# A change to a kernel

A Trainium2 kernel in raw Bass. Each change is traced through the code before it is run; then its result is given, and at the end why.

## The inputs

From the reference program:

~~~python
kernel_name = 'mk_seq_postln_d1_jaxref_r4_b9217c'
_drawn_inputs = setup_inputs
def setup_inputs(seed: int=0):
    np.random.seed(seed)
    _w = jnp.asarray
    def _L0_attn_setup():
        import jax, jax.numpy as jnp
        import numpy as np
        B, S, D = (2, 512, 1024)
        NH, NKV = (32, 8)
        HD = D // NH
        NREP = NH // NKV
        SCALE = HD ** (-0.5)
        key = jax.random.key(seed)
        kx, kq, kk, kv, ko = jax.random.split(key, 5)
        s = 0.02
        return {'x': jax.random.normal(kx, (B, S, D), dtype=jnp.float32), 'wq': jax.random.normal(kq, (D, NH * HD), dtype=jnp.float32) * s, 'wk': jax.random.normal(kk, (D, NKV * HD), dtype=jnp.float32) * s, 'wv': jax.random.normal(kv, (D, NKV * HD), dtype=jnp.float32) * s, 'wo': jax.random.normal(ko, (NH * HD, D), dtype=jnp.float32) * s}
    _L0_attn_in = _L0_attn_setup()
    def _L0_ffn_setup():
        import jax, jax.numpy as jnp
        import numpy as np
        B, S, IN, OUT = (4, 512, 1024, 1024)
        E, K, R = (8, 2, 16)
        CAP_FACTOR = 3.0
        ALPHA = 1.0 / R
        LN_EPS = 1e-05
        key = jax.random.key(seed)
        ks = jax.random.split(key, 6)
        return {'x': jax.random.normal(ks[0], (B, S, IN), dtype=jnp.float32), 'weight': jax.random.normal(ks[1], (OUT, IN), dtype=jnp.float32) * 0.02, 'lora_A': jax.random.normal(ks[2], (E, IN, R), dtype=jnp.float32) / np.sqrt(R), 'lora_B': jax.random.normal(ks[3], (E, R, OUT), dtype=jnp.float32) * 0.02, 'gw1': jax.random.normal(ks[4], (4 * E, IN), dtype=jnp.float32) * 0.02, 'gb1': jnp.zeros((4 * E,), dtype=jnp.float32), 'ln_gamma': jnp.ones((4 * E,), dtype=jnp.float32), 'ln_beta': jnp.zeros((4 * E,), dtype=jnp.float32), 'gw2': jax.random.normal(ks[5], (E, 4 * E), dtype=jnp.float32) * 0.02, 'gb2': jnp.zeros((E,), dtype=jnp.float32)}
    _L0_ffn_in = _L0_ffn_setup()
    _d = {'L0_attn_x': _L0_attn_in['x'], 'L0_attn_wq': _L0_attn_in['wq'], 'L0_attn_wk': _L0_attn_in['wk'], 'L0_attn_wv': _L0_attn_in['wv'], 'L0_attn_wo': _L0_attn_in['wo'], 'L0_ffn_weight': _L0_ffn_in['weight'], 'L0_ffn_lora_A': _L0_ffn_in['lora_A'], 'L0_ffn_lora_B': _L0_ffn_in['lora_B'], 'L0_ffn_gw1': _L0_ffn_in['gw1'], 'L0_ffn_gb1': _L0_ffn_in['gb1'], 'L0_ffn_ln_gamma': _L0_ffn_in['ln_gamma'], 'L0_ffn_ln_beta': _L0_ffn_in['ln_beta'], 'L0_ffn_gw2': _L0_ffn_in['gw2'], 'L0_ffn_gb2': _L0_ffn_in['gb2']}
    _x0 = _d['L0_attn_x']
    _d['L0_attn_x'] = jax.random.normal(jax.random.fold_in(jax.random.key(seed), 1), (2, 2048, 1024), dtype=_x0.dtype)
    del _x0
    return _d
def setup_inputs(seed=0):
    import zlib
    import numpy as np
    out = dict(_drawn_inputs(seed))
    spreads = {'L0_ffn_gb1': (0.0, 0.8),
     'L0_ffn_ln_gamma': (1.0, 0.6),
     'L0_ffn_ln_beta': (0.0, 0.8),
     'L0_ffn_gb2': (0.0, 0.369)}
    factors = {'L0_attn_wq': 5.303,
     'L0_attn_wk': 5.276,
     'L0_ffn_lora_A': 3.626,
     'L0_ffn_lora_B': 3.624,
     'L0_ffn_gw1': 4.077,
     'L0_ffn_gw2': 4.125}
    for name, (base, spread) in spreads.items():
        noise = np.random.default_rng([zlib.crc32(name.encode()), seed]).standard_normal(out[name].shape)
        drawn = base * np.exp(spread * noise) if base else spread * noise
        out[name] = jnp.asarray(drawn.astype(out[name].dtype))
    for name, factor in factors.items():
        out[name] = (out[name] * factor).astype(out[name].dtype)
    return out
~~~

## The kernel

This version passes the check below. Parts that the changes do not touch are left out, as marked.

~~~python
import concourse.bass as bass
from concourse import mybir
from collections import namedtuple
from contextlib import ExitStack
import numpy as np
F32 = mybir.dt.float32
F32R = mybir.dt.float32r
BF16 = mybir.dt.bfloat16
I32 = mybir.dt.int32
U32 = mybir.dt.uint32
ALU = mybir.AluOpType
ACT = mybir.ActivationFunctionType
AX = mybir.AxisListType
P = 128
BANK = 512
B, S, D = 2, 2048, 1024
N = B * S
NH, NKV, HD = 32, 8, 32
REP = NH // NKV
KC = D // P
SCALE = HD ** -0.5
NEG = -1e30
E, R, TOPK = 8, 16, 2
GH = 4 * E
CAPACITY = int(3.0 * N / E)
LN_EPS = 1e-5
def make_identity(pool, ident, sem):
    pool.memset(ident[:, :], 0.0).then_inc(sem, 1)
    pool.wait_ge(sem, 1)
    pool.affine_select(out=ident[:, :], in_=ident[:, :], compare_op=ALU.not_equal, fill=1.0,
                       base=0, pattern=[[-1, P]], channel_multiplier=1).then_inc(sem, 1)
def matmul3(pe, out, lhs_hi, lhs_lo, rhs_hi, rhs_lo, first, last):
# ... lines 33 to 39 stand in the diff
    KV = NKV * HD
    WC = D + 2 * KV
    QG, KG, VG = D // P, KV // P, SUB
    G = QG + KG + VG
    GB = 7
    WB = 3
    T_AT = 4
    assert G % GB == 0 and G % 2 == 0
# ... lines 48 to 62 stand in the diff
        w_lo_done = sem("p1_w_lo_done")
        x_in = [sem(f"p1_x_in{k}") for k in range(KC)]
        xT_hi_done = sem("p1_xT_hi_done")
        xT_lo_done = sem("p1_xT_lo_done")
        group_done = sem("p1_group_done")
        out_hi_done = sem("p1_out_hi_done")
        evacuated = sem("p1_evacuated")
        stored = [sem(f"p1_stored{i}") for i in range(2)]
        HALF = (QG + KG) // 2 * 32 + VG // 2 * 16
# ... lines 72 to 80 stand in the diff
                if k >= WB:
                    sp.wait_ge(w_lo_done, k - WB + 1)
                rows = slice(k * P, (k + 1) * P)
# ... lines 84 to 90 stand in the diff
                    if g < QG + KG:
                        hi, lo, r = (q_hi, q_lo, g) if g < QG else (k_hi, k_lo, g - QG)
                        rows = slice(r * P, (r + 1) * P)
                        sp.dma_start(hi[rows, cols], out_hi[:, g % 2, :].bitcast(F32)).then_inc(stored[g % 2], 16)
                        sp.dma_start(lo[rows, cols], out_lo[:, g % 2, :].bitcast(F32)).then_inc(stored[g % 2], 16)
                    else:
                        s = g - QG - KG
                        sp.dma_start(v_d[:, :, bass.ds(t * SUB + s, 1), :].rearrange("g p t d -> p g (t d)"),
                                     v_out[:, g % 2, :].rearrange("p (g d) -> p g d", d=HD)
                                     ).then_inc(stored[g % 2], 16)
# ... lines 101 to 106 stand in the diff
            for k in range(KC):
                sp.wait_ge(xT_lo_done, k + 1)
                load_x(1, k)
            tile(0)
            with sp.Fori(0, NT // 2 - 2) as i:
                tile(2 * i + 1)
# ... lines 113 to 123 stand in the diff
                    cols = slice(g * P, (g + 1) * P)
                    return matmul3(pe, bank[:, :], w_hi[:, k, cols], w_lo[:, k, cols],
                                   xh[:, k, :], xl[:, k, :], k == 0, k == KC - 1)
# ... lines 127 to 139 stand in the diff
                for g in range(GB):
                    done = product(0, g, k)
                    if k == KC - 1:
                        done.then_inc(group_done, 1)
            tile(0, 0, begin=GB)
# ... lines 145 to 153 stand in the diff
            def tile(t, par, last=False):
                for g in range(G):
                    if g < QG + KG:
                        act.wait_ge(stored[g % 2], stored_before(t, g))
                        act.wait_ge(group_done, t * G + g + 1)
                        act.activation(out_hi[:, g % 2, :], acc[g % GB][:, :], ACT.Copy).then_inc(out_hi_done, 1)
                    if T_AT <= g < T_AT + KC and not last:
                        split_x(t + 1, 1 - par, g - T_AT)
            for k in range(KC):
                split_x(0, 0, k)
                act.wait_ge(w_in[k % WB], 48 * (k // WB + 1))
                act.activation(w_hi[:, k, :], w_raw[:, k % WB, :], ACT.Copy).then_inc(w_hi_done, 1)
            tile(0, 0)
            with act.Fori(0, NT // 2 - 1) as i:
# ... lines 168 to 175 stand in the diff
                                  ALU.subtract).then_inc(xT_lo_done, 1)
            def tile(t, par, last=False):
                for g in range(G):
                    bank = acc[g % GB]
                    if g < QG + KG:
                        dve.wait_ge(out_hi_done, t * (QG + KG) + g + 1)
                        dve.tensor_tensor(out_lo[:, g % 2, :], bank[:, :], out_hi[:, g % 2, :].bitcast(F32),
                                          ALU.subtract).then_inc(evacuated, 1)
                    else:
                        dve.wait_ge(stored[g % 2], stored_before(t, g))
                        dve.wait_ge(group_done, t * G + g + 1)
# ... lines 187 to 192 stand in the diff
                dve.tensor_tensor(w_lo[:, k, :], w_raw[:, k % WB, :], w_hi[:, k, :].bitcast(F32),
                                  ALU.subtract).then_inc(w_lo_done, 1)
            tile(0, 0)
            with dve.Fori(0, NT // 2 - 1) as i:
# ... lines 197 to 207 stand in the diff
            self.den0 = until_split.enter_context(nc.sbuf_tensor("p3_den0", [P, S // 4], F32))
        self.a_lo0 = sb("p3_a_lo0", [P, KC, P], F32R)
        with ExitStack() as until_last_chunks:
            tmp = lambda name, shape, dt=F32: until_last_chunks.enter_context(nc.sbuf_tensor(name, shape, dt))
            self.q_st0 = tmp("p2_q_st0", [P, S // BANK, REP, BANK], F32R)
            self.k_st0 = tmp("p2_k_st0", [P, S], F32R)
            self.v0 = tmp("p2_v0", [P, S // P, HD])
            self.q_st1 = tmp("p2_q_st1", [P, S // BANK, REP, BANK], F32R)
        with ExitStack() as after_wo:
            tmp = lambda name, shape, dt=F32: after_wo.enter_context(nc.sbuf_tensor(name, shape, dt))
# ... lines 218 to 251 left out
    def vector(self, dve):
        def split_wo(n):
            dve.wait_ge(self.wo_in[n], 16)
            dve.tensor_copy(self.wo_hi[:, n, :], self.wo_raw[n][:, :]).then_inc(self.wo_hi_done, 1)
            dve.wait_ge(self.wo_hi_done, n + 1)
            dve.tensor_tensor(self.wo_lo[:, n, :], self.wo_raw[n][:, :], self.wo_hi[:, n, :].bitcast(F32), ALU.subtract
                              ).then_inc(self.wo_lo_done, 1)
        dve.wait_ge(self.den_in[0], 64)
        dve.reciprocal(self.den0[:, :], self.den0[:, :]).then_inc(self.rec_done[0], 1)
        for n in range(4):
            split_wo(n)
        dve.wait_ge(self.a_in, 16 * (1 + REP))
        dve.tensor_tensor(self.a_raw[:, :, :], self.a_raw[:, :, :], self.recip[:, :, :], ALU.mult).then_inc(self.a_done, 1)
        for n in range(4, KC):
            split_wo(n)
        dve.wait_ge(self.a_done, 1)
        dve.tensor_copy(self.a_hi0[:, :, :], self.a_raw[:, :, :]).then_inc(self.a_hi_done, 1)
# ... lines 269 to 275 stand in the diff
    CK = 512
    NK = S // CK
    SUB = CK // P
    NT = S // P
    ROWS = 3 * HD
    STEPS = [(c, t) for c in range(NC) for t in range(2 * c + 2)]
    NS = len(STEPS)
# ... lines 283 to 292 left out
    PB = 22
# ... lines 294 to 316 left out
    ITEMS = []
# ... lines 318 to 320 left out
    NI = len(ITEMS)
    def item_heads(i):
        return SUB // key_tiles(*(ITEMS[i][k] for k in (1, 3, 4)))
    def item_keys(i):
        return P * key_tiles(*(ITEMS[i][k] for k in (1, 3, 4)))
    def item_width(i):
        return CK if ITEMS[i][0] == "maxrow" else item_heads(i) * item_keys(i)
    def items_read(i):
        return sum(item[0] == "score" for item in ITEMS[:i + 1])
# ... lines 330 to 336 stand in the diff
            for i in range(i0, i1):
                out[s0 + (i - i0) * (s1 - s0) // (i1 - i0)].append((i // NI, i % NI))
        return out
    STEADY = place([(0, AHEAD), (NS, NI + AHEAD)])
    OPENING = place([(0, FIRST_AHEAD)] + [(FIRST_STEP[2 * c] - 2, ROW_AT[c] + 1) for c in range(1, NK)]
                    + [(NS, NI + AHEAD)])
    CLOSING = [[(ahead, i) for ahead, i in items if not ahead] for items in STEADY]
    QM = 3
    bank_of = lambda i: i % QM
    bank_user = lambda i: i - QM if i >= QM else max(x for x in range(NI) if x % QM == i) - NI
# ... lines 347 to 350 left out
    def at_least(engine, semaphore, value):
        if value > 0:
            engine.wait_ge(semaphore, value)
    ctx = ExitStack()
    with ctx:
# ... lines 356 to 380 stand in the diff
        m_in = [[sem(f"p2_m_in{i}_{c}") for c in range(NK)] for i in range(2)]
        item_done = sem("p2_item_done")
        item_read = sem("p2_item_read")
        neg_done = sem("p2_neg_done")
        max_done = sem("p2_max_done")
        scored = sem("p2_scored")
        exp_done = sem("p2_exp_done")
        slot_done = sem("p2_slot_done")
        added = sem("p2_added")
# ... lines 390 to 392 left out
        def over(engine):
            engine.wait_ge(slot_done, NG * NSL)
            engine.wait_ge(chunk_done, (NG - 1) * NCHUNK + LAST_SUMS.chunks[NC])
            engine.wait_ge(o_read, NG * NC)
            for i in range(2):
                engine.wait_ge(o_stored[i], 16 * NG * NC)
        def banks_read(pe):
# ... lines 400 to 426 stand in the diff
                sp.dma_start(aT_d[bass.ds(g * P, P), cols], o_raw[c % 2][:, 0:CQ]).then_inc(o_stored[c % 2], 16)
                sp.dma_start(den_d[bass.ds(g * REP, REP), cols], o_raw[c % 2][0:P:HD, CQ:2 * CQ]
                             ).then_inc(o_stored[c % 2], 16)
            def group(n, par, placed, load=True, more=True, last=False):
                b, g = batch_head(n)
                b1, g1 = batch_head(n + 1)
                b2, g2 = batch_head(n + 2)
# ... lines 434 to 455 left out
                for _, what, c in sorted(events):
# ... lines 457 to 462 left out
                    elif what == "reciprocals":
                        opening.send_reciprocals(sp)
                    elif what == "load wo":
                        if c > 1:
                            sp.wait_ge(scored, n * NS + FIRST_STEP[2 * (c // 2)])
                        opening.load_wo(sp, c)
                    elif what == "next rows":
# ... lines 470 to 500 stand in the diff
            group(NG - 2, 0, STEADY, load=False)
# ... lines 502 to 507 stand in the diff
            pool.memset(mask_k[:, :], 0.0).then_inc(ident_done, 1)
            pool.wait_ge(ident_done, 4)
            pool.tensor_copy(ident_bf[:, :], ident[:, :]).then_inc(consts_done, 1)
            pool.affine_select(out=mask_q[:, :], in_=mask_q[:, :], compare_op=ALU.is_ge, fill=NEG,
# ... lines 512 to 517 stand in the diff
                    for t in range(1, plan.pooled[c]):
                        s = FIRST_STEP[c] + t
                        pool.wait_ge(exp_done, n * NS + s + 1)
                        if t == 1:
                            at_least(pool, chunk_done, n * NCHUNK + max(0, plan.chunks[c] - 1))
# ... lines 523 to 527 left out
                                               ALU.add).then_inc(added, 1)
            group(0, SUMS)
# ... lines 530 to 564 stand in the diff
                if t == 0 and c % 2 == 0:
                    pe.wait_ge(m_in[par][c // 2], q_loads(n, par) // 3)
                keys, q0, pair = k_st[par][0:ROWS + 1, t * P:(t + 1) * P], (c % 2) * CQ, km[s % 2]
                if t >= 2 * c:
                    first = t - 2 * c
                    for x in range(1, first - 1, -1):
                        four = pair[:, x, :].rearrange("p (h q) -> p h q", h=REP)
                        last = pe.matmul(four, keys, q_st[par][0:ROWS + 1, c // 2, :, q0 + x * P:q0 + (x + 1) * P],
                                         start=True, stop=x > first)
                    last = pe.matmul(four, ident_bf[:, :], mask_k[:, :].unsqueeze(1).to_broadcast([P, REP, P]),
                                     start=False, stop=True)
                else:
                    for x in range(2):
                        two = pair[:, x, :].rearrange("p (h q) -> p h q", h=2)
                        last = pe.matmul(two, keys, q_st[par][0:ROWS + 1, c // 2, 2 * x:2 * x + 2, q0:q0 + CQ],
# ... lines 580 to 586 left out
            def values(n, par, sl, plan):
                c, steps = SLOTS[sl]
                if sl == 0:
                    pe.wait_ge(v_in[par], q_loads(n, par) // 3)
                pe.wait_ge(exp_done, n * NS + steps[-1] + 1)
                if steps[0] == FIRST_STEP[c]:
                    at_least(pe, o_read, n * NC + c)
                for s in steps:
                    t = STEPS[s][1]
                    last = weighted(v[par][:, t, :], probs[(n * NS + s) % PB], 0, offset(s), t == 0)
                    if not plan.on_pool(s):
                        last = weighted(ones[:, :], probs[(n * NS + s) % PB], CQ, offset(s), False)
                last.then_inc(slot_done, 1)
                if t == 2 * c + 1 and plan.pooled[c]:
                    pe.wait_ge(added, n * NADD + plan.adds_before[c + 1])
                    weighted(ones[:, :], psums[c % 2], CQ, 0, False).then_inc(chunk_done, 1)
            def group(n, par, placed, plan=SUMS):
                for sl, (_, steps) in enumerate(SLOTS):
# ... lines 605 to 623 stand in the diff
            values(NG - 1, 1, NSL - 1, LAST_SUMS)
        def scalar(act):
# ... lines 626 to 632 left out
            def negate(m, i):
                c = ITEMS[i][1]
                act.wait_ge(item_done, m * NI + i + 1)
                act.activation(neg_max[c][:, :], qm[bank_of(i)][0:REP * SUB, 0:P], ACT.Copy, scale=-1.0
                               ).then_inc(neg_done, 1)
# ... lines 638 to 667 left out
                    elif started:
                        output(n - 1, NC - 1, SUMS)
# ... lines 670 to 705 stand in the diff
        self.engine, self.semaphore, self.held, self.base, self.n = engine, semaphore, held, 0, 0
    def start(self, base):
        self.base, self.n = base, 0
    def link(self, instruction):
        self.n += 1
        instruction.then_inc(self.semaphore, 1)
        self.engine.wait_ge(self.semaphore, self.base + self.n)
    def hold(self):
        self.engine.sem_inc(self.held, 1)
def feed_forward(nc, sem, opening, over, banks_read, x, aT_d, wT, ag, lora_B, gw2T_in, rows_in, den_d, rec_d, y_d, yTh_d, yTl_d, low_d, out):
    ER = E * R
    AG = ER + GH
    NT = N // P
    HALF = D // 2
    ROWS = 3 * GH + E
    x_t = x.rearrange("b (t p) d -> (b t) p d", p=P)
    out_t = out.rearrange("b (t p) d -> (b t) p d", p=P)
    y_t = y_d.rearrange("(t p) d -> t p d", p=P)
    ctx = ExitStack()
# ... lines 725 to 731 stand in the diff
        experts_i = sb("p3_experts_i", [P, E], I32)
        ag_w = sb("p3_ag_w", [P, KC, 2 * AG], F32R)
# ... lines 734 to 740 stand in the diff
        a_hi = [opening.a_hi0, sb("p3_a_hi1", [P, KC, P], F32R)]
        a_lo = [opening.a_lo0, sb("p3_a_lo1", [P, KC, P], F32R)]
# ... lines 743 to 776 left out
        YB, TB = 4, 3
# ... lines 778 to 793 left out
        ident_done, pool_const = sem("p3_ident_done"), sem("p3_pool_const")
# ... lines 795 to 828 left out
        REC_AT = 7
# ... lines 830 to 1310 left out
def build(nc, xT, wT, ag, gw2T, rows, x, wq, wk, wv, wo, lora_B, out):
    dram = lambda name, shape: nc.dram_tensor(name, shape, F32, kind="Internal").ap()
    q_hi, q_lo = dram("q_hi", [D, N]), dram("q_lo", [D, N])
    k_hi, k_lo = dram("k_hi", [NKV * HD, N]), dram("k_lo", [NKV * HD, N])
    v_d = dram("v", [NKV, P, N // P, HD])
    aT_d = dram("attended_T", [D, N])
    den_d, rec_d = dram("denominators", [NH, N]), dram("reciprocals", [NH, N])
    y_d = dram("y", [N, D])
    yTh_d, yTl_d = dram("yT_hi", [N // P, P, KC, P]), dram("yT_lo", [N // P, P, KC, P])
# ... lines 1320 to 1333 stand in the diff
        def _(pool):
            attention.gpsimd(pool)
# ... lines 1336 to 1349 stand in the diff
_OUT = ((B, S, D), "float32")
def kernel(**inputs):
    import numpy as _np
    import concourse.bacc as _bacc
    from concourse.bass_utils import run_bass_kernel_spmd as _run
    given = {name: _np.asarray(a) for name, a in inputs.items()}
# ... lines 1356 to 1363 left out
    laid.update((name, given[name]) for name in _INS)
    nc = _bacc.Bacc("TRN2", target_bir_lowering=False, num_devices=1)
    arrays, args = {}, []
    for name, a in laid.items():
        a = _np.ascontiguousarray(a)
        arrays[f"in_{name}"] = a
        args.append(nc.dram_tensor(f"in_{name}", a.shape, mybir.dt.from_np(a.dtype), kind="ExternalInput").ap())
    args.append(nc.dram_tensor("out", _OUT[0], mybir.dt.from_np(_np.dtype(_OUT[1])), kind="ExternalOutput").ap())
    build(nc, *args)
    return _run(nc, [arrays], core_ids=[0]).results[0]["out"]
~~~

## The check

Each version is built for the chip and then run in the instruction-level simulator with its race detector on. The run must end, and the outputs must be finite and agree with the reference within bounds. A version can fail by a data race, a semaphore race, a deadlock, NaN or inf, wrong values, a read of memory that it has not written, or a refusal by the build. The simulator fills memory that was never written with NaN and refuses most reads of bytes that still belong to an earlier tile. The race detector takes semaphore waits and drains, with what follows from them, as order. Queue order serves between TensorE's matmuls and transposes, except in the row-tile case below; on another engine it does not order a compute instruction's write after an earlier compute instruction's read, whatever the distance. It also counts as data races, when nothing orders them, two engines on one PSUM bank and 32-partition quadrant, reads included; two matmuls from different row tiles of one tiling mode into one bank and quadrant; and two Pool instructions in which different Q7 cores both read or both write the same 16 partitions, the cores being counted from each operand's start partition. A wait on an engine's compute instruction covers its earlier compute instructions. Most reads of SBUF or PSUM bytes last written under another tensor's name are refused, padding included.

## Change 1, to the kernel above

~~~diff
--- before.py
+++ after.py
@@ -33,7 +33,11 @@
     pe.matmul(out, lhs_hi, rhs_hi, start=first, stop=False)
     pe.matmul(out, lhs_hi, rhs_lo, start=False, stop=False)
     return pe.matmul(out, lhs_lo, rhs_hi, start=False, stop=last)
-def project_qkv(nc, sem, xT, wq, wk, wv, q_hi, q_lo, k_hi, k_lo, v_d):
+Programs = namedtuple("Programs", "sync gpsimd tensor scalar vector")
+Projected = namedtuple("Projected", "weights_split last_tile first_batch_stored all_stored products_done banks_free")
+class Ahead:
+    sync = tensor = vector = None
+def project_qkv(nc, sem, ahead, xT, wq, wk, wv, q_hi, q_lo, k_hi, k_lo, v_d):
     TT = 512
     NT = N // TT
     SUB = TT // P
@@ -48,15 +52,16 @@
     ctx = ExitStack()
     with ctx:
         sb = lambda name, shape, dt: ctx.enter_context(nc.sbuf_tensor(name, shape, dt))
-        w_hi = sb("p1_w_hi", [P, KC, WC], F32R)
-        w_lo = sb("p1_w_lo", [P, KC, WC], F32R)
         w_raw = sb("p1_w_raw", [P, WB, WC], F32)
         x_raw = sb("p1_x_raw", [P, KC, TT], F32)
-        xT_hi = [sb(f"p1_xT_hi{i}", [P, KC, TT], F32R) for i in range(2)]
-        xT_lo = [sb(f"p1_xT_lo{i}", [P, KC, TT], F32R) for i in range(2)]
+        xT_hi, xT_lo = [sb("p1_xT_hi0", [P, KC, TT], F32R)], [sb("p1_xT_lo0", [P, KC, TT], F32R)]
         out_hi = sb("p1_out_hi", [P, 2, TT], F32R)
         out_lo = sb("p1_out_lo", [P, 2, TT], F32R)
         v_out = sb("p1_v_out", [P, 2, KV], F32)
+        xT_hi.append(sb("p1_xT_hi1", [P, KC, TT], F32R))
+        xT_lo.append(sb("p1_xT_lo1", [P, KC, TT], F32R))
+        w_hi = sb("p1_w_hi", [P, KC, WC], F32R)
+        w_lo = sb("p1_w_lo", [P, KC, WC], F32R)
         acc = [ctx.enter_context(nc.psum_tensor(f"p1_acc{i}", [P, BANK], F32)) for i in range(GB)]
         w_in = [sem(f"p1_w_in{i}") for i in range(WB)]
         w_hi_done = sem("p1_w_hi_done")
@@ -72,9 +77,22 @@
         def stored_before(t, g):
             n = g // 2
             return t * HALF + min(n, (QG + KG) // 2) * 32 + max(0, n - (QG + KG) // 2) * 16
-        block = ctx.enter_context(nc.Block())
-        @block.sync
-        def _(sp):
+        def weights_split(engine):
+            engine.wait_ge(w_lo_done, KC)
+        def last_tile(engine):
+            engine.wait_ge(xT_lo_done, NT * KC)
+            engine.wait_ge(group_done, (NT - 1) * G)
+        def first_batch_stored(engine):
+            for i in range(2):
+                engine.wait_ge(stored[i], NT // B * HALF)
+        def all_stored(engine):
+            for i in range(2):
+                engine.wait_ge(stored[i], NT * HALF)
+        def products_done(engine):
+            engine.wait_ge(group_done, NT * G)
+        def banks_free(engine, groups):
+            engine.wait_ge(evacuated, (NT - 1) * G + groups)
+        def sync(sp):
             def load_x(t, k):
                 sp.dma_start(x_raw[:, k, :], xT[k * P:(k + 1) * P, bass.ds(t * TT, TT)]).then_inc(x_in[k], 16)
             def load_w(k):
@@ -84,7 +102,7 @@
                 sp.dma_start(w_raw[:, k % WB, 0:D], wq[rows, :]).then_inc(w_in[k % WB], 16)
                 sp.dma_start(w_raw[:, k % WB, D:D + KV], wk[rows, :]).then_inc(w_in[k % WB], 16)
                 sp.dma_start(w_raw[:, k % WB, D + KV:WC], wv[rows, :]).then_inc(w_in[k % WB], 16)
-            def tile(t, load=True):
+            def tile(t, load=True, last=False):
                 for g in range(G):
                     sp.wait_ge(evacuated, t * G + g + 1)
                     cols = bass.ds(t * TT, TT)
@@ -101,6 +119,8 @@
                     if T_AT < g <= T_AT + KC and load:
                         sp.wait_ge(xT_lo_done, (t + 1) * KC + g - T_AT)
                         load_x(t + 2, g - T_AT - 1)
+                    if last:
+                        ahead.sync(sp, g)
             for k in range(KC):
                 load_x(0, k)
                 load_w(k)
@@ -113,11 +133,8 @@
                 tile(2 * i + 2)
             tile(NT - 3)
             tile(NT - 2, load=False)
-            tile(NT - 1, load=False)
-            for i in range(2):
-                sp.wait_ge(stored[i], NT * HALF)
-        @block.tensor
-        def _(pe):
+            tile(NT - 1, load=False, last=True)
+        def tensor(pe):
             def product(par, g, k):
                 xh, xl, bank = xT_hi[par], xT_lo[par], acc[g % GB]
                 if g < QG + KG:
@@ -127,13 +144,15 @@
                 rows = slice((g - QG - KG) * P, (g - QG - KG + 1) * P)
                 return matmul3(pe, bank[:, 0:KV], xh[:, k, rows], xl[:, k, rows],
                                w_hi[:, k, D + KV:WC], w_lo[:, k, D + KV:WC], k == 0, k == KC - 1)
-            def tile(t, par, begin=0):
+            def tile(t, par, begin=0, last=False):
                 pe.wait_ge(xT_lo_done, (t + 1) * KC)
                 for g in range(begin, G):
                     pe.wait_ge(evacuated, t * G + g + 1 - GB)
                     for k in range(KC):
                         done = product(par, g, k)
                     done.then_inc(group_done, 1)
+                    if last:
+                        ahead.tensor(pe, g)
             for k in range(KC):
                 pe.wait_ge(w_lo_done, k + 1)
                 pe.wait_ge(xT_lo_done, k + 1)
@@ -145,9 +164,8 @@
             with pe.Fori(0, NT // 2 - 1) as i:
                 tile(2 * i + 1, 1)
                 tile(2 * i + 2, 0)
-            tile(NT - 1, 1)
-        @block.scalar
-        def _(act):
+            tile(NT - 1, 1, last=True)
+        def scalar(act):
             def split_x(t, par, k):
                 act.wait_ge(x_in[k], 16 * t + 16)
                 act.activation(xT_hi[par][:, k, :], x_raw[:, k, :], ACT.Copy).then_inc(xT_hi_done, 1)
@@ -168,8 +186,7 @@
                 tile(2 * i + 1, 1)
                 tile(2 * i + 2, 0)
             tile(NT - 1, 1, last=True)
-        @block.vector
-        def _(dve):
+        def vector(dve):
             def split_x(t, par, k):
                 dve.wait_ge(xT_hi_done, t * KC + k + 1)
                 dve.tensor_tensor(xT_lo[par][:, k, :], x_raw[:, k, :], xT_hi[par][:, k, :].bitcast(F32),
@@ -187,6 +204,8 @@
                         dve.tensor_copy(v_out[:, g % 2, :], bank[:, 0:KV]).then_inc(evacuated, 1)
                     if T_AT <= g < T_AT + KC and not last:
                         split_x(t + 1, 1 - par, g - T_AT)
+                    if last:
+                        ahead.vector(dve, g)
             for k in range(KC):
                 split_x(0, 0, k)
                 dve.wait_ge(w_hi_done, k + 1)
@@ -197,11 +216,22 @@
                 tile(2 * i + 1, 1)
                 tile(2 * i + 2, 0)
             tile(NT - 1, 1, last=True)
-Programs = namedtuple("Programs", "sync gpsimd tensor scalar vector")
+        return (Programs(sync, None, tensor, scalar, vector),
+                Projected(weights_split, last_tile, first_batch_stored, all_stored, products_done, banks_free))
 class Opening:
     def __init__(self, nc, sem, ctx, wo, aT_d, den_d, rec_d):
         self.wo, self.aT_d, self.den_d, self.rec_d = wo, aT_d, den_d, rec_d
         sb = lambda name, shape, dt=F32: ctx.enter_context(nc.sbuf_tensor(name, shape, dt))
+        with ExitStack() as until_over:
+            tmp = lambda name, shape, dt=F32: until_over.enter_context(nc.sbuf_tensor(name, shape, dt))
+            NK, SUB = S // BANK, BANK // P
+            self.part_max = [tmp(f"p2_part_max{c}", [P, REP, SUB, c + 1]) for c in range(NK)]
+            self.row_max = [tmp(f"p2_row_max{c}", [P, REP * SUB]) for c in range(NK)]
+            self.neg_max = [tmp(f"p2_neg_max{c}", [REP * SUB, P], F32R) for c in range(NK)]
+            self.ident = tmp("p2_ident", [P, P])
+            self.ident_bf, self.mask_q, self.mask_k = (tmp(f"p2_{n}", [P, P], BF16) for n in ("ident_bf", "mask_q", "mask_k"))
+            self.ones = tmp("p2_ones", [P, HD])
+        self.x_sb0, self.p3_ident = sb("p3_x0", [P, D]), sb("p3_ident", [P, P])
         self.a_raw, self.recip = sb("p3_a_raw", [P, KC, P]), sb("p3_recip", [P, KC, P])
         self.a_hi0 = sb("p3_a_hi0", [P, KC, P], F32R)
         with ExitStack() as until_split:
@@ -269,7 +299,7 @@
         dve.wait_ge(self.a_hi_done, 1)
         dve.tensor_tensor(self.a_lo0[:, :, :], self.a_raw[:, :, :], self.a_hi0[:, :, :].bitcast(F32), ALU.subtract
                           ).then_inc(self.a_lo_done, 1)
-def attend(nc, sem, opening, q_hi, q_lo, k_hi, k_lo, v_d, aT_d, den_d):
+def attend(nc, sem, opening, ahead, projected, q_hi, q_lo, k_hi, k_lo, v_d, aT_d, den_d):
     NG = B * NKV
     CQ = 256
     NC = S // CQ
@@ -330,7 +360,9 @@
     NR = items_read(NI - 1)
     AHEAD = NI // 2
     ROW_AT = [ITEMS.index(("maxrow", c)) for c in range(NK)]
-    FIRST_AHEAD = ROW_AT[0] + 1
+    BETWEEN = {9: 2, 10: 5, 11: 5, 12: 4, 13: 4}
+    FIRST_AHEAD = sum(BETWEEN.values())
+    assert ROW_AT[0] == FIRST_AHEAD - BETWEEN[13] - 1 and FIRST_AHEAD < ROW_AT[1]
     def place(marks):
         out = [[] for _ in range(NS)]
         for (s0, i0), (s1, i1) in zip(marks, marks[1:]):
@@ -356,25 +388,21 @@
         sb = lambda name, shape, dt: ctx.enter_context(nc.sbuf_tensor(name, shape, dt))
         ps = lambda name, shape: ctx.enter_context(nc.psum_tensor(name, shape, F32))
         rest_of_q = sb("p2_rest_of_q", [P, S // P * HD + BANK * REP], F32)
-        ident = sb("p2_ident", [P, P], F32)
-        ident_bf = sb("p2_ident_bf", [P, P], BF16)
-        mask_q = sb("p2_mask_q", [P, P], BF16)
-        mask_k = sb("p2_mask_k", [P, P], BF16)
-        ones = sb("p2_ones", [P, HD], F32)
+        ident, ident_bf, mask_q, mask_k, ones = (opening.ident, opening.ident_bf, opening.mask_q, opening.mask_k,
+                                                 opening.ones)
+        part_max, row_max, neg_max = opening.part_max, opening.row_max, opening.neg_max
         q_st = [opening.q_st0, opening.q_st1]
         k_st = [opening.k_st0, sb("p2_k_st1", [P, S], F32R)]
         v = [opening.v0, sb("p2_v1", [P, NT, HD], F32)]
         probs = [sb(f"p2_probs{i}", [P, REP, CQ], F32) for i in range(PB)]
         psums = [sb(f"p2_psums{i}", [P, REP, CQ], F32) for i in range(2)]
-        part_max = [sb(f"p2_part_max{c}", [P, REP, SUB, c + 1], F32) for c in range(NK)]
-        row_max = [sb(f"p2_row_max{c}", [P, REP * SUB], F32) for c in range(NK)]
-        neg_max = [sb(f"p2_neg_max{c}", [REP * SUB, P], F32R) for c in range(NK)]
         o_raw = [sb(f"p2_o_raw{i}", [P, 2 * CQ], F32) for i in range(2)]
         qm = [ps(f"p2_qm{i}", [P, BANK]) for i in range(QM)]
         km = [ps(f"p2_km{i}", [P, 2, BANK]) for i in range(2)]
         o_ps = ps("p2_o", [P, BANK])
         ident_done = sem("p2_ident_done")
         consts_done = sem("p2_consts_done")
+        ones_done = sem("p2_ones_done")
         q_in = [[sem(f"p2_q_in{i}_{c}") for c in range(NK)] for i in range(2)]
         k_in = [[sem(f"p2_k_in{i}_{c}") for c in range(NK)] for i in range(2)]
         v_in = [sem(f"p2_v_in{i}") for i in range(2)]
@@ -400,27 +428,38 @@
             pe.wait_ge(item_read, NG * NR)
             pe.wait_ge(neg_done, NG * NK)
             pe.wait_ge(o_read, NG * NC)
+        def load_q(sp, b, g, par, c):
+            rows, cols = bass.ds(g * P, P), bass.ds(b * S + c * CK, CK)
+            for at, src in ((0, q_hi), (HD, q_lo), (2 * HD, q_hi)):
+                sp.dma_start(q_st[par][at:at + HD, c, :, :].bitcast(F32),
+                             src[rows, cols].rearrange("(h d) t -> d h t", d=HD)).then_inc(q_in[par][c], 16)
+        def load_k(sp, b, g, par, c):
+            rows, cols = bass.ds(g * HD, HD), bass.ds(b * S + c * CK, CK)
+            for at, src in ((0, k_hi), (HD, k_hi), (2 * HD, k_lo)):
+                sp.dma_start(k_st[par][at:at + HD, c * CK:(c + 1) * CK].bitcast(F32), src[rows, cols]
+                             ).then_inc(k_in[par][c], 16)
+        def load_v(sp, b, g, par):
+            sp.dma_start(v[par][:, :, :],
+                         v_d[bass.ds(g, 1), :, bass.ds(b * NT, NT), :].rearrange("g p t d -> (g p) t d")
+                         ).then_inc(v_in[par], 16)
+        def send_max(sp, m, par, c):
+            sp.wait_ge(neg_done, m * NK + c + 1)
+            sp.dma_start(q_st[par][ROWS:ROWS + 1, c, :, :].bitcast(F32),
+                         neg_max[c][:, :].bitcast(F32)).then_inc(m_in[par][c], 16)
+        def loads_ahead(sp, g):
+            if g == 1:
+                projected.last_tile(sp)
+                projected.first_batch_stored(sp)
+            if 1 <= g <= NK:
+                load_k(sp, 0, 0, 0, g - 1)
+                load_q(sp, 0, 0, 0, g - 1)
+            if g == NK + 1:
+                load_v(sp, 0, 0, 0)
+            if g == 12:
+                send_max(sp, 0, 0, 0)
         def sync(sp):
             def batch_head(n):
                 return n // NKV % B, n % NKV
-            def load_q(b, g, par, c):
-                rows, cols = bass.ds(g * P, P), bass.ds(b * S + c * CK, CK)
-                for at, src in ((0, q_hi), (HD, q_lo), (2 * HD, q_hi)):
-                    sp.dma_start(q_st[par][at:at + HD, c, :, :].bitcast(F32),
-                                 src[rows, cols].rearrange("(h d) t -> d h t", d=HD)).then_inc(q_in[par][c], 16)
-            def load_k(b, g, par, c):
-                rows, cols = bass.ds(g * HD, HD), bass.ds(b * S + c * CK, CK)
-                for at, src in ((0, k_hi), (HD, k_hi), (2 * HD, k_lo)):
-                    sp.dma_start(k_st[par][at:at + HD, c * CK:(c + 1) * CK].bitcast(F32), src[rows, cols]
-                                 ).then_inc(k_in[par][c], 16)
-            def load_v(b, g, par):
-                sp.dma_start(v[par][:, :, :],
-                             v_d[bass.ds(g, 1), :, bass.ds(b * NT, NT), :].rearrange("g p t d -> (g p) t d")
-                             ).then_inc(v_in[par], 16)
-            def send_max(m, par, c):
-                sp.wait_ge(neg_done, m * NK + c + 1)
-                sp.dma_start(q_st[par][ROWS:ROWS + 1, c, :, :].bitcast(F32),
-                             neg_max[c][:, :].bitcast(F32)).then_inc(m_in[par][c], 16)
             def store_o(n, b, g, c):
                 sp.wait_ge(o_read, n * NC + c + 1)
                 cols = bass.ds(b * S + c * CQ, CQ)
@@ -470,31 +509,27 @@
                         opening.load_next_rows(sp)
                     elif what == "load q":
                         sp.wait_ge(scored, n * NS + FIRST_STEP[2 * c + 2])
-                        load_q(b2, g2, par, c)
+                        load_q(sp, b2, g2, par, c)
                     elif what == "load k":
                         sp.wait_ge(scored, n * NS + FIRST_STEP[NC - 1] + SUB * (c + 1))
-                        load_k(b2, g2, par, c)
+                        load_k(sp, b2, g2, par, c)
                     elif what == "load v":
                         sp.wait_ge(slot_done, n * NSL)
-                        load_v(b1, g1, 1 - par)
+                        load_v(sp, b1, g1, 1 - par)
                     elif what == "store o":
                         store_o(n, b, g, c)
                     elif what == "store o before":
                         store_o(n - 1, *before, c)
                     elif what == "max":
-                        send_max(n, par, c)
+                        send_max(sp, n, par, c)
                     else:
-                        send_max(n + 1, 1 - par, c)
+                        send_max(sp, n + 1, 1 - par, c)
+            projected.products_done(sp)
+            projected.all_stored(sp)
             for c in range(NK):
-                load_k(0, 0, 0, c)
-                load_q(0, 0, 0, c)
-                if c == 1:
-                    load_v(0, 0, 0)
-                    send_max(0, 0, 0)
-            for c in range(NK):
-                load_k(0, 1, 1, c)
-                load_q(0, 1, 1, c)
-            load_v(0, 1, 1)
+                load_k(sp, 0, 1, 1, c)
+                load_q(sp, 0, 1, 1, c)
+            load_v(sp, 0, 1, 1)
             group(0, 0, OPENING)
             for n in range(1, NG - 2):
                 group(n, n % 2, STEADY)
@@ -502,6 +537,7 @@
             group(NG - 1, 1, CLOSING, load=False, more=False, last=True)
             store_o(NG - 1, B - 1, NKV - 1, NC - 1)
         def gpsimd(pool):
+            projected.weights_split(pool)
             make_identity(pool, ident, ident_done)
             pool.memset(ones[:, :], 1.0).then_inc(consts_done, 1)
             pool.memset(mask_q[:, :], 0.0).then_inc(ident_done, 1)
@@ -512,6 +548,15 @@
                                base=0, pattern=[[-1, P]], channel_multiplier=1).then_inc(consts_done, 1)
             pool.affine_select(out=mask_k[:, :], in_=mask_k[:, :], compare_op=ALU.is_ge, fill=NEG,
                                base=0, pattern=[[1, P]], channel_multiplier=-1).then_inc(consts_done, 1)
+            pool.wait_ge(consts_done, 4)
+            for i in range(2):
+                if i == 0:
+                    projected.last_tile(pool)
+                else:
+                    pool.wait_ge(ones_done, 1)
+                    projected.products_done(pool)
+                pool.memset(k_st[i][ROWS:ROWS + 1, :].bitcast(F32), 1.0).then_inc(ones_done, 1)
+            pool.wait_ge(ones_done, 2)
             def group(n, plan):
                 for c in range(NC):
                     sums = psums[c % 2]
@@ -530,35 +575,46 @@
             for n in range(1, NG - 1):
                 group(n, SUMS)
             group(NG - 1, LAST_SUMS)
+        def score_item(pe, m, par, i):
+            user = bank_user(i)
+            if ITEMS[user][0] == "maxrow":
+                at_least(pe, neg_done, (m if user >= 0 else m - 1) * NK + ITEMS[user][1] + 1)
+            else:
+                at_least(pe, item_read, (m if user >= 0 else m - 1) * NR + items_read(user % NI))
+            bank = qm[bank_of(i)]
+            if ITEMS[i][0] == "maxrow":
+                c = ITEMS[i][1]
+                pe.wait_ge(max_done, m * NK + c + 1)
+                pe.transpose(bank[0:REP * SUB, 0:P], row_max[c][:, :], ident[:, :]).then_inc(item_done, 1)
+                return
+            _, c, h, sub, j = ITEMS[i]
+            if (h, sub, j) == (0, 0, 0):
+                pe.wait_ge(q_in[par][c], q_loads(m, par))
+                pe.wait_ge(k_in[par][c], q_loads(m, par))
+            keys = item_keys(i)
+            heads = item_heads(i)
+            for x in range(heads):
+                last = pe.matmul(bank[:, x * keys:(x + 1) * keys], q_st[par][0:ROWS, c, h + x, sub * P:(sub + 1) * P],
+                                 k_st[par][0:ROWS, j * CK:j * CK + keys], start=x == 0, stop=j < c)
+            if j == c:
+                diagonal = bank[:, 0:heads * keys].rearrange("p (h k) -> p h k", h=heads)[:, :, keys - P:keys]
+                last = pe.matmul(diagonal, ident_bf[:, :], mask_q[:, :].unsqueeze(1).to_broadcast([P, heads, P]),
+                                 start=False, stop=True)
+            last.then_inc(item_done, 1)
+        def q_loads(m, par):
+            return 24 * (m - par) + 48
+        def items_ahead(pe, g):
+            if g not in BETWEEN:
+                return
+            first = sum(n for at, n in BETWEEN.items() if at < g)
+            if first == 0:
+                pe.wait_ge(ident_done, 2)
+                pe.wait_ge(consts_done, 4)
+            for i in range(first, first + BETWEEN[g]):
+                if i < QM:
+                    projected.banks_free(pe, 8 + i)
+                score_item(pe, 0, 0, i)
         def tensor(pe):
-            def item(m, par, i):
-                user = bank_user(i)
-                if ITEMS[user][0] == "maxrow":
-                    at_least(pe, neg_done, (m if user >= 0 else m - 1) * NK + ITEMS[user][1] + 1)
-                else:
-                    at_least(pe, item_read, (m if user >= 0 else m - 1) * NR + items_read(user % NI))
-                bank = qm[bank_of(i)]
-                if ITEMS[i][0] == "maxrow":
-                    c = ITEMS[i][1]
-                    pe.wait_ge(max_done, m * NK + c + 1)
-                    pe.transpose(bank[0:REP * SUB, 0:P], row_max[c][:, :], ident[:, :]).then_inc(item_done, 1)
-                    return
-                _, c, h, sub, j = ITEMS[i]
-                if (h, sub, j) == (0, 0, 0):
-                    pe.wait_ge(q_in[par][c], q_loads(m, par))
-                    pe.wait_ge(k_in[par][c], q_loads(m, par))
-                keys = item_keys(i)
-                heads = item_heads(i)
-                for x in range(heads):
-                    last = pe.matmul(bank[:, x * keys:(x + 1) * keys], q_st[par][0:ROWS, c, h + x, sub * P:(sub + 1) * P],
-                                     k_st[par][0:ROWS, j * CK:j * CK + keys], start=x == 0, stop=j < c)
-                if j == c:
-                    diagonal = bank[:, 0:heads * keys].rearrange("p (h k) -> p h k", h=heads)[:, :, keys - P:keys]
-                    last = pe.matmul(diagonal, ident_bf[:, :], mask_q[:, :].unsqueeze(1).to_broadcast([P, heads, P]),
-                                     start=False, stop=True)
-                last.then_inc(item_done, 1)
-            def q_loads(m, par):
-                return 24 * (m - par) + 48
             def scores(n, par, s):
                 c, t = STEPS[s]
                 at_least(pe, exp_done, n * NS + s - 1)
@@ -605,19 +661,18 @@
                     for s in steps:
                         leading = 1 if s == steps[0] else 0
                         for ahead, i in placed[s][:leading]:
-                            item(n + ahead, (par + ahead) % 2, i)
+                            score_item(pe, n + ahead, (par + ahead) % 2, i)
                         scores(n, par, s)
                         for ahead, i in placed[s][leading:]:
-                            item(n + ahead, (par + ahead) % 2, i)
+                            score_item(pe, n + ahead, (par + ahead) % 2, i)
                     if sl > 0:
                         values(n, par, sl - 1, plan)
                     elif n > 0:
                         values(n - 1, 1 - par, NSL - 1, SUMS)
-            pe.wait_ge(ident_done, 2)
-            pe.wait_ge(consts_done, 6)
-            for i in range(FIRST_AHEAD):
-                item(0, 0, i)
+            projected.banks_free(pe, 14)
+            pe.wait_ge(ones_done, 1)
             group(0, 0, OPENING)
+            pe.wait_ge(ones_done, 2)
             for n in range(1, NG - 1):
                 group(n, n % 2, STEADY)
             group(NG - 1, 1, CLOSING, LAST_SUMS)
@@ -670,36 +725,39 @@
             for i in range(FIRST_AHEAD):
                 if ITEMS[i][0] == "maxrow":
                     negate(0, i)
+            projected.products_done(act)
             group(0, OPENING)
             for n in range(1, NG - 1):
                 group(n, STEADY)
             group(NG - 1, CLOSING, LAST_SUMS)
             output(NG - 1, NC - 1, LAST_SUMS)
+        def max_item(dve, m, i):
+            if ITEMS[i][0] == "maxrow":
+                return
+            _, c, h, sub, j = ITEMS[i]
+            heads = item_heads(i)
+            dve.wait_ge(item_done, m * NI + i + 1)
+            dve.reduce_max(part_max[c][:, h:h + heads, sub, j], qm[bank_of(i)][:, 0:item_width(i)].rearrange(
+                "p (h k) -> p h k", h=heads), AX.X).then_inc(item_read, 1)
+            if (h + heads, sub, j) == (REP, SUB - 1, c):
+                dve.wait_ge(item_read, m * NR + items_read(i))
+                dve.reduce_max(row_max[c][:, :], part_max[c][:, :, :, :].rearrange("p h s j -> p (h s) j"), AX.X).then_inc(max_done, 1)
+        def maxima_ahead(dve, g):
+            if g in BETWEEN:
+                first = sum(n for at, n in BETWEEN.items() if at < g)
+                for i in range(first, first + BETWEEN[g]):
+                    max_item(dve, 0, i)
         def vector(dve):
-            def item(m, i):
-                if ITEMS[i][0] == "maxrow":
-                    return
-                _, c, h, sub, j = ITEMS[i]
-                heads = item_heads(i)
-                dve.wait_ge(item_done, m * NI + i + 1)
-                dve.reduce_max(part_max[c][:, h:h + heads, sub, j], qm[bank_of(i)][:, 0:item_width(i)].rearrange(
-                    "p (h k) -> p h k", h=heads), AX.X).then_inc(item_read, 1)
-                if (h + heads, sub, j) == (REP, SUB - 1, c):
-                    dve.wait_ge(item_read, m * NR + items_read(i))
-                    dve.reduce_max(row_max[c][:, :], part_max[c][:, :, :, :].rearrange("p h s j -> p (h s) j"), AX.X).then_inc(max_done, 1)
             def group(n, placed):
                 for items in placed:
                     for ahead, i in items:
-                        item(n + ahead, i)
-            for i in range(2):
-                dve.memset(k_st[i][ROWS:ROWS + 1, :].bitcast(F32), 1.0).then_inc(consts_done, 1)
-            for i in range(FIRST_AHEAD):
-                item(0, i)
+                        max_item(dve, n + ahead, i)
             group(0, OPENING)
             for n in range(1, NG - 1):
                 group(n, STEADY)
             group(NG - 1, CLOSING)
             opening.vector(dve)
+        ahead.sync, ahead.tensor, ahead.vector = loads_ahead, items_ahead, maxima_ahead
         return Programs(sync, gpsimd, tensor, scalar, vector), over, banks_read
 class Chain:
     def __init__(self, engine, semaphore, held):
@@ -725,7 +783,7 @@
     with ctx:
         sb = lambda name, shape, dt=F32: ctx.enter_context(nc.sbuf_tensor(name, shape, dt))
         ps = lambda name, shape: ctx.enter_context(nc.psum_tensor(name, shape, F32))
-        ident = sb("p3_ident", [P, P])
+        ident = opening.p3_ident
         ones = sb("p3_ones", [P, P])
         eps = sb("p3_eps", [P, 1])
         experts = sb("p3_experts", [P, E])
@@ -734,7 +792,7 @@
         gw2T = sb("p3_gw2T", [GH, E])
         rows = sb("p3_rows", [P, ROWS])
         wm_raw = sb("p3_wm_raw", [P, D])
-        x_sb = [sb(f"p3_x{i}", [P, D]) for i in range(2)]
+        x_sb = [opening.x_sb0, sb("p3_x1", [P, D])]
         y = [sb(f"p3_y{i}", [P, D]) for i in range(2)]
         a_raw = opening.a_raw
         recip = opening.recip
@@ -1320,14 +1378,17 @@
     low_d = dram("low", [N // P, P, E * R])
     with ExitStack() as ctx:
         sem = lambda name: ctx.enter_context(nc.semaphore(name))
-        project_qkv(nc, sem, xT, wq, wk, wv, q_hi, q_lo, k_hi, k_lo, v_d)
+        ahead = Ahead()
+        projection, projected = project_qkv(nc, sem, ahead, xT, wq, wk, wv, q_hi, q_lo, k_hi, k_lo, v_d)
         opening = Opening(nc, sem, ctx, wo, aT_d, den_d, rec_d)
-        attention, over, banks_read = attend(nc, sem, opening, q_hi, q_lo, k_hi, k_lo, v_d, aT_d, den_d)
+        attention, over, banks_read = attend(nc, sem, opening, ahead, projected, q_hi, q_lo, k_hi, k_lo, v_d,
+                                               aT_d, den_d)
         mixing = feed_forward(nc, sem, opening, over, banks_read, x, aT_d, wT, ag, lora_B, gw2T, rows, den_d, rec_d,
                               y_d, yTh_d, yTl_d, low_d, out)
         block = ctx.enter_context(nc.Block())
         @block.sync
         def _(sp):
+            projection.sync(sp)
             attention.sync(sp)
             mixing.sync(sp)
         @block.gpsimd
@@ -1336,14 +1397,17 @@
             mixing.gpsimd(pool)
         @block.tensor
         def _(pe):
+            projection.tensor(pe)
             attention.tensor(pe)
             mixing.tensor(pe)
         @block.scalar
         def _(act):
+            projection.scalar(act)
             attention.scalar(act)
             mixing.scalar(act)
         @block.vector
         def _(dve):
+            projection.vector(dve)
             attention.vector(dve)
             mixing.vector(dve)
 _INS = ["L0_attn_x", "L0_attn_wq", "L0_attn_wk", "L0_attn_wv", "L0_attn_wo", "L0_ffn_lora_B"]
~~~

### Trace

**Step 1. Hunks in order.**
- `Programs`, `Projected`, `Ahead` defined; `project_qkv` gains `ahead`.
- p1 SBUF order becomes `w_raw, x_raw, xT_hi0, xT_lo0, out_hi, out_lo, v_out, xT_hi1, xT_lo1, w_hi, w_lo`.
- p1's own `nc.Block()` removed; six wait helpers on `w_lo_done`, `xT_lo_done`, `group_done`, `stored`, `evacuated`.
- SP, PE and DVE call `ahead.*` in tile 7; SP's closing `stored` waits removed.
- `Opening` allocates maxima, `ident`, masks and `ones` first, then `x_sb0`, `p3_ident`.
- `BETWEEN`, `FIRST_AHEAD` = 2+5+5+4+4 = 20; new semaphore `ones_done`.
- Loads lifted out; `loads_ahead`; SP waits `products_done`, `all_stored` before the par-1 loads.
- Pool: `weights_split` first; `k_st` ones rows move from DVE to Pool.
- `score_item`, `items_ahead`, `banks_free(pe, 14)`; `products_done(act)`; `max_item`, `maxima_ahead`.
- p3 uses `opening.p3_ident`, `opening.x_sb0`; one block holds all phases.

**Step 2. Constants and what the removed block carried.** NT = 8, G = 8+2+4 = 14, GB = 7, HALF = 5·32+2·16 = 192. The block boundary separated all of p1 from p2. p1's tensors are freed on return, so p2 tensors alias them while tile 7 runs. The Trainium skill does not say how addresses are handed out. A stack from offset 0 is assumed, as the reordering implies.

p1 layout in KiB per partition: `w_raw` 0–18, `x_raw` 18–34, `xT_hi0` 34–50, `xT_lo0` 50–66, `out_hi` 66–70, `out_lo` 70–74, `v_out` 74–76, `xT_hi1` 76–92, `xT_lo1` 92–108, `w_hi` 108–156, `w_lo` 156–204. The total is unchanged.

**Step 3. SBUF aliasing in `Opening`.**
- `until_over`: `part_max` 64+128+192+256 B, `row_max` 256, `neg_max` 2048, `ident` 512, three bf16 768, `ones` 128, in all 4352 B, inside `w_raw`.
- It is freed, so `x_sb0` takes 0–4 and `p3_ident` 4–4.5, covering those 4352 B. No p2 tensor lands on the constants.
- `a_raw` 4.5–8.5, `recip` –12.5, `a_hi0` –16.5, `a_lo0` (over `den0`) –20.5.
- `q_st0` is 4·4·512·4 B = 32 KiB, 20.5–52.5; `k_st0` 52.5–60.5; `v0` 60.5–62.5; `q_st1` 62.5–94.5.

Does Pool's `memset` of `ident` overwrite `w_raw` still being read? `weights_split` waits `w_lo_done >= 8`. DVE's subtract follows `w_hi_done`, so ACT's reads are covered too.

Do the early loads hit live data? `q_st0`, `k_st0` and `v0` lie on `x_raw` and the parity-0 `xT`. `last_tile` waits `xT_lo_done >= 64`, ending all `x_raw` reads, and `group_done >= 98`, ending tile 6, the last parity-0 reader. Tile 7 reads 76–108. Pool's `k_st[0]` row takes the same wait.

`q_st1` covers `out_hi`, `out_lo`, `v_out` and `xT_hi1`. Its loads follow `products_done` (112) and `all_stored` (1536 = 8·192); the stores follow `evacuated`. Ordered.

`k_st1`, `v1`, `probs`, `psums`, `o_raw` come after `Opening`'s retained tensors, whose lines 218–251 are left out. `rest_of_q` is 512+2048 words = 10 KiB, which suits retained space ending at 84.5 and padded to 94.5. Above that lie only `xT_lo1`, `w_hi`, `w_lo`, read by PE. Pool (`k_st[1]`), SP and ACT (`probs`, `o_raw`) each wait `products_done`; `psums` follow `exp_done`.

When p3 writes `x_sb0` and `p3_ident` depends on `over`, whose use is in left-out lines.

**Step 4. Semaphores.**
- `stored[i] >= 4·192 = 768` at g = 1 of tile 7: can different increments meet it? Several DMAs share the semaphore. The producers wait `stored_before(t, g)`, which passes through 768 at (4, 0) and (4, 1), before the stores of tile 4 are issued. The value 768 therefore means exactly tiles 0–3, batch 0, and SP knows it through `evacuated`.
- `consts_done`: the total is now four, all from Pool (`ones`, `ident_bf`, two masks). PE waits 4; Pool waits 4. The old 6 included the two DVE memsets.
- `ones_done`: the second memset is issued after `wait_ge(ones_done, 1)`, so 1 names row 96 of `k_st[0]`. `score_item` reads `0:ROWS` = 0:96 only. `scores` reads `0:ROWS + 1` after `ones_done >= 1` for par 0 and `>= 2` for par 1. Both memsets use partition 96, hence one Q7 core, and are separated by a wait.
- `q_loads(0, 0)` = 48 = three DMAs of 16, unchanged.

**Step 5. PSUM.** `acc[0..6]` take banks 0–6; `qm[0..2]` alias banks 0–2, `km` 3–6, `o_ps` 7. In tile 7, group g uses bank g % 7: bank 0 last at g = 7, bank 1 at 8, bank 2 at 9.
- `banks_free(pe, 8 + i)` waits `evacuated >= 98+8+i`: 106 covers g = 7, 107 g = 8, 108 g = 9. Items 0, 1 issue after g = 9 and item 2 after g = 10. Each bank is released by DVE's subtract, which follows ACT's copy.
- Groups 10–13 use banks 3–6, so no later projection matmul writes banks 0–2. Items fall between whole groups, so no open accumulation loses its bits.
- The Trainium skill, PSUM — Partial Sum Buffer, forbids different row tiles writing one bank together. Projection contracts 128 rows and items 96 or 128, all from partition 0, and every bank reuse sits behind a semaphore.
- `km` writes follow `banks_free(pe, 14)`, `evacuated >= 112`.

**Step 6. Deadlock walk.** The assert gives `ROW_AT[0]` = 20−4−1 = 15, the last item of g = 12. Chunk 0 has 16 (head, sub) pairs; with packed heads its score items number fewer than 15. The `ITEMS` lines are left out, so the order is not visible.
- PE ranges: g9 items 0–1, g10 2–6, g11 7–11, g12 12–15, g13 16–19. DVE uses the same ranges.
- PE item 2 waits `evacuated >= 108`; DVE evacuates g = 9 after `out_hi_done`, free of items.
- PE item 3 waits for DVE's read of item 0, done in `maxima_ahead(9)`. Item 5 waits for the read of item 2, in `maxima_ahead(10)`, after DVE evacuates g = 10. That needs `group_done` 109, issued before item 2, and `stored_before(7, 10)`, stores of g = 8. SP has no blocking wait before those.
- Product g = 11 waits `evacuated >= 103`, long met.
- Item 15 waits `max_done >= 1`, raised at a score item below 15, which DVE reaches by `maxima_ahead(12)`.
- ACT has no work after g = 9, then reaches `negate(0, 15)` before `products_done`. Lines 638–667 are left out.
- SP at g = 12 waits `neg_done >= 1` after storing g = 12. DVE's g = 13 needs only g = 11's store. PE item 18 (bank 0) waits `neg_done >= 1`, which is met. No cycle appears.
- `send_max(sp, 0, 0, 0)` writes row 96 of `q_st0`, after `last_tile`, and appears once as before.

**Step 7. Placement and names.** `OPENING` starts at `(0, 20)`; `FIRST_AHEAD < ROW_AT[1]` keeps the marks rising, and any failure would be at the assert. `neg_max` and `row_max` at 0–4.25 KiB are written after item waits that follow `consts_done`, itself after `w_lo_done >= 8`. Every early read has a writer under its own name. Items 0–19 find chunks 0–3 loaded at g = 1–4.

**Step 8. Forecast.** No printed line leaves an aliased access unordered, and no cycle was found. The riskiest new accesses are the early loads into `q_st0` over `xT_hi0`, closed by `engine.wait_ge(group_done, (NT - 1) * G)`, and the writes into `qm`, closed by `projected.banks_free(pe, 8 + i)`. Residual risk lies in the assumed layout and the left-out lines, most likely as a data race. A pass is expected.

Verdict before the run: it passes the check (chance of passing: 66 in 100).

### Result

The version passed the check. It also gave the right result on a Trainium2 chip.

## Why change 1 passed

A near version failed with a data race:

~~~text
RaceCondition: Serialization hazard (Pool instruction with Q7 core 0 writing SBUF partitions 96-111 then Pool instruction with Q7 core 6 writing SBUF partitions 96-111): the earlier instruction is Pool instruction #15 and engine Pool is only synchronized with Pool instructions through #14 when the current instruction issues; two Q7 cores both reading, or both writing, the same 16 SBUF partitions at the same time can corrupt data and hang the Pool engine (seen on trn2 hardware). Make the Pool engine wait for the earlier instruction's completion before it issues the current one.
Earlier instruction:
[cut]
~~~

From that version to this one:

~~~diff
--- before.py
+++ after.py
@@ -557,4 +557,5 @@
                     projected.products_done(pool)
                 pool.memset(k_st[i][ROWS:ROWS + 1, :].bitcast(F32), 1.0).then_inc(ones_done, 1)
+            pool.wait_ge(ones_done, 2)
             def group(n, plan):
                 for c in range(NC):
~~~

The change moves the two `k_st` ones-row memsets from DVE to Pool. `pool.memset(k_st[i][ROWS:ROWS + 1, :].bitcast(F32), 1.0)` starts at partition 96 (`ROWS = 3 * HD`). The check counts Q7 cores from each operand's start partition, so core 0 writes partitions 96-111, as the message's earlier instruction does. Pool's next work in `group` is likely a full-width add into `psums`, where core 6 serves 96-111; the message's text does not name the tensors, and the add's lines are left out.

The rule comes from the check and the message: two different cores writing the same 16 partitions need a completion wait, even on different tensors. In the near version nothing made Pool wait for the second memset; `exp_done` and `chunk_done` are raised by other engines, and PE waits `ones_done` 2 only after group 0. `pool.wait_ge(ones_done, 2)` closes it. `pool.wait_ge(consts_done, 4)` does the same before the first memset.

The Trainium skill, GPSIMD Engine Reference, says consecutive Pool instructions are no barrier between cores. The near version on a chip: not run.

The trace in hindsight. The trace missed the nearest risk: it never examined `pool.wait_ge(ones_done, 2)`. Step 4 compared the two memsets only with each other ("hence one Q7 core"), not with the full-width Pool instructions around them, and step 8 ranked the `q_st0` loads and `qm` writes as riskiest. Steps 3 and 5 closed the aliasing, on an assumed stack layout and bank order. Step 3 also rested on left-out `Opening` lines, step 6 on left-out `ITEMS` and ScalarE lines. The pass, on the chip too, settles these doubts: no unordered alias, no cycle, and the assert holds.

To carry over. When a write to a partition slice that does not start at 0 is moved onto Pool, check that a Pool wait for the earlier instruction's completion, or an explicit Pool drain, separates it from the full-width Pool instructions before and after it, whatever tensors they touch.
